# A change to a kernel

A Trainium2 kernel in raw Bass. Each change is traced through the code before it is run; then its result is given, and at the end why.

## The inputs

From the reference program:

~~~python
kernel_name = 'mk_prb_d1_jaxref_r8_ddfff2'
_drawn_inputs = setup_inputs
def setup_inputs(seed: int=0):
    np.random.seed(seed)
    _w = jnp.asarray
    def _L0_attn_setup():
        import jax, jax.numpy as jnp
        import numpy as np
        D_MODEL = 128
        N_HEADS = 16
        HEAD_DIM = D_MODEL // N_HEADS
        ROPE_BASE = 10000.0
        def _rope(q, k):
            S, Dh = (q.shape[1], q.shape[-1])
            inv_freq = 1.0 / ROPE_BASE ** (jnp.arange(0, Dh, 2, dtype=jnp.float32) / Dh)
            t = jnp.arange(S, dtype=jnp.float32)
            freqs = jnp.outer(t, inv_freq)
            emb = jnp.concatenate([freqs, freqs], axis=-1)
            cos = jnp.cos(emb)[None, :, None, :]
            sin = jnp.sin(emb)[None, :, None, :]
            def rotate_half(v):
                v1, v2 = (v[..., :Dh // 2], v[..., Dh // 2:])
                return jnp.concatenate([-v2, v1], axis=-1)
            return (q * cos + rotate_half(q) * sin, k * cos + rotate_half(k) * sin)
        key = jax.random.key(seed)
        ks = jax.random.split(key, 5)
        B, S = (1, 512)
        scale = 1.0 / np.sqrt(D_MODEL)
        x = jax.random.normal(ks[0], (B, S, D_MODEL), dtype=jnp.float32)
        Wq = jax.random.normal(ks[1], (D_MODEL, D_MODEL), dtype=jnp.float32) * scale
        Wk = jax.random.normal(ks[2], (D_MODEL, D_MODEL), dtype=jnp.float32) * scale
        Wv = jax.random.normal(ks[3], (D_MODEL, D_MODEL), dtype=jnp.float32) * scale
        Wo = jax.random.normal(ks[4], (D_MODEL, D_MODEL), dtype=jnp.float32) * scale
        return {'x': x, 'Wq': Wq, 'Wk': Wk, 'Wv': Wv, 'Wo': Wo}
    _L0_attn_in = _L0_attn_setup()
    def _L0_ffn_setup():
        import jax, jax.numpy as jnp
        import numpy as np
        B, N, C, F, E, K = (2, 256, 128, 512, 8, 2)
        key = jax.random.key(seed)
        k = jax.random.split(key, 6)
        xavier1 = float(np.sqrt(6.0 / (C + F)))
        xavier2 = float(np.sqrt(6.0 / (F + C)))
        return {'x': jax.random.normal(k[0], (B, N, C), dtype=jnp.float32), 'router_w': jax.random.normal(k[1], (E, C), dtype=jnp.float32) * 0.01, 'w1': jax.random.uniform(k[2], (E, F, C), dtype=jnp.float32, minval=-xavier1, maxval=xavier1), 'b1': jnp.zeros((E, F), dtype=jnp.float32), 'w2': jax.random.uniform(k[3], (E, C, F), dtype=jnp.float32, minval=-xavier2, maxval=xavier2), 'b2': jnp.zeros((E, C), dtype=jnp.float32)}
    _L0_ffn_in = _L0_ffn_setup()
    _d = {'L0_attn_x': _L0_attn_in['x'], 'L0_attn_Wq': _L0_attn_in['Wq'], 'L0_attn_Wk': _L0_attn_in['Wk'], 'L0_attn_Wv': _L0_attn_in['Wv'], 'L0_attn_Wo': _L0_attn_in['Wo'], 'L0_ffn_router_w': _L0_ffn_in['router_w'], 'L0_ffn_w1': _L0_ffn_in['w1'], 'L0_ffn_b1': _L0_ffn_in['b1'], 'L0_ffn_w2': _L0_ffn_in['w2'], 'L0_ffn_b2': _L0_ffn_in['b2']}
    _x0 = _d['L0_attn_x']
    _d['L0_attn_x'] = jax.random.normal(jax.random.fold_in(jax.random.key(seed), 1), (4, 1024, 128), dtype=_x0.dtype)
    del _x0
    return _d
def setup_inputs(seed=0):
    import zlib
    import numpy as np
    out = dict(_drawn_inputs(seed))
    spreads = {'L0_ffn_b1': (0.0, 0.1), 'L0_ffn_b2': (0.0, 0.1)}
    factors = {}
    for name, (base, spread) in spreads.items():
        noise = np.random.default_rng([zlib.crc32(name.encode()), seed]).standard_normal(out[name].shape)
        drawn = base * np.exp(spread * noise) if base else spread * noise
        out[name] = jnp.asarray(drawn.astype(out[name].dtype))
    for name, factor in factors.items():
        out[name] = (out[name] * factor).astype(out[name].dtype)
    return out
~~~

## The kernel

This version passes the check below. Parts that the changes do not touch are left out, as marked.

~~~python
from contextlib import ExitStack
import concourse.bass as bass
from concourse import mybir
F32 = mybir.dt.float32
BF16 = mybir.dt.bfloat16
ACT = mybir.ActivationFunctionType
ALU = mybir.AluOpType
AX_X = mybir.AxisListType.X
P = 128
B, S, C = 4, 1024, 128
T = S // P
NT = B * T
H, DH = 16, 8
HG = 4
G = H // HG
UNITS = B * G
E, F = 8, 512
FC = F // P
HALF = 512
PARTS = 3
KROWS = PARTS * PARTS * DH
KALL = KROWS + 2
SCALE = DH ** -0.5
BIG = 1e30
EPS = 1e-5
class Steps:
    def __init__(self, eng, sem, base=0):
        self.eng, self.sem, self.base, self.n = eng, sem, base, 0
    def done(self, ins):
        ins.then_inc(self.sem, 1)
        self.n += 1
    def settle(self):
        self.eng.wait_ge(self.sem, self.base + self.n)
def past(n):
    return not (isinstance(n, int) and n == 0)
def max_items():
    items = [(0, [0, 1, 2, 3], P), (1, [0, 1, 2, 3], 2 * P)]
    items += [(qb, hs, HALF) for qb in (2, 3) for hs in ([0, 1], [2, 3])]
    items += [(qb, [h], 2 * HALF) for qb in range(4, T) for h in range(HG)]
    return items
def attention_steps():
    return [(c, kb, max(0, kb - 4 * c) * P) for c in range(2) for kb in range(4 * c + 4)]
def block_program(nc, x, wq, wqs, wk, wks, wv, wo, router, w1, b1, w2, b2, cos_t, sin_t, consts, out,
                  parts_d, heads_d):
    ctx = ExitStack()
    with ctx:
        def sb(name, shape, dt=F32):
            return ctx.enter_context(nc.sbuf_tensor(name, shape, dt))
        def psum(name, shape):
            return ctx.enter_context(nc.psum_tensor(name, shape, F32))
        def sem(name):
            return ctx.enter_context(nc.semaphore(name))
        ITEMS, STEPS = max_items(), attention_steps()
        NI, NS = len(ITEMS), len(STEPS)
        MI = NI + 1
        W_END = 8
# ... lines 57 to 60 left out
        xnT = sb("xnT", [P, S])
        xnT_all = sb("xnT_all", [P, B * S])
        tq = sb("tq", [P, S])
        tk = sb("tk", [P, S])
        qr = sb("qr", [P, S])
        kr = sb("kr", [P, S])
        qsplit = sb("qsplit", [P, PARTS, S], BF16)
        ksplit = sb("ksplit", [P, PARTS, S], BF16)
        cos_s = sb("cos_s", [P, S])
        sin_s = sb("sin_s", [P, S])
# ... lines 71 to 73 left out
        v_all = sb("v_all", [P, UNITS, T, HG * DH])
        logits = sb("logits", [P, NT, E])
        r_a = sb("r_a", [P, NT, E])
        r_b = sb("r_b", [P, NT, E])
        one1 = sb("one1", [P, NT, E])
        one2 = sb("one2", [P, NT, E])
        gates = sb("gates", [P, NT, E])
        r_s = sb("r_s", [P, 4, NT])
# ... lines 82 to 87 left out
        qstk = [sb(f"qstk{i}", [KALL, HG, S], BF16) for i in range(2)]
        kstk = [sb(f"kstk{i}", [KALL, HG, S], BF16) for i in range(2)]
        probs = [sb(f"probs{i}", [P, HG, HALF]) for i in range(3)]
        vst = [sb(f"vst{i}", [P, T, HG, 32]) for i in range(2)]
        oraw = [sb(f"oraw{i}", [P, HALF]) for i in range(2)]
        mx = [sb(f"mx{i}", [P, HG, T]) for i in range(2)]
        mneg = [sb(f"mneg{i}", [P, P], BF16) for i in range(2)]
        mrow = [sb(f"mrow{i}", [2 * HG * T, P], BF16) for i in range(2)]
        w1_s = [sb(f"w1_s{i}", [P, F]) for i in range(2)]
        w2_s = [sb(f"w2_s{i}", [P, FC, C]) for i in range(2)]
        b1_s = sb("b1_s", [P, E, FC])
        hid = sb("hid", [P, FC, HALF])
        b2_blk = sb("b2_blk", [P, NT // 2, C])
        gT = sb("gT", [P, 2, P])
        bank = ctx.enter_context(nc.psum_tensor("bank", [P, 8, HALF], F32))
        pair = [bank[:, 2 * i:2 * i + 2, :].rearrange("p a b -> p (a b)") for i in range(4)]
        st = [bank[:, i, :] for i in range(3)]
        pv = bank[:, 3, :]
        ms = [pair[2], pair[3]]
# ... lines 107 to 115 left out
        mrow_stored = [sem(f"mrow_stored{i}") for i in range(2)]
        stack_loaded = [sem(f"stack_loaded{i}") for i in range(2)]
# ... lines 118 to 121 left out
        LN = 3
        def st_of(n):
            return st[n % 3]
        def item_slots(j):
            lo, hi = j * NI // W_END, (j + 1) * NI // W_END
            return range(lo, hi) if j < W_END else ()
        @block.sync
        def _(sp):
# ... lines 130 to 134 left out
            for tab, src in ((cos_s, cos_t), (sin_s, sin_t)):
                for h in range(H):
                    sp.dma_start(tab[h * DH:(h + 1) * DH, :], src).then_inc(s["tab_loaded"], 16)
            sp.wait_ge(s["x_loaded"], 16)
            for b in range(1, B):
                sp.dma_start(x_all[:, b * T:(b + 1) * T, :],
                             x[b * S:(b + 1) * S, :].rearrange("(t p) c -> p t c", p=P)).then_inc(s["x_loaded"], 16)
                sp.wait_ge(s["x_loaded"], 16 * (b + 1))
            sp.dma_start(b1_s[:], b1).then_inc(s["ffn_b_loaded"], 16)
            sp.wait_ge(s["ones_ready"], 1)
            for t in range(NT // 2):
                sp.dma_start(b2_blk[t * E:(t + 1) * E, t, :], b2).then_inc(s["ffn_b_loaded"], 16)
            def sequence(b):
                for n, (ready, tile) in enumerate(((s["q_split"], qsplit), (s["k_split"], ksplit))):
                    sp.wait_ge(ready, b + 1)
                    sp.dma_start(parts_d[n, :, bass.ds(b * G, G), :, :].rearrange("a g r s -> (g r) a s"),
                                 tile[:]).then_inc(s["scratch_written"], 16)
# ... lines 152 to 155 left out
            def load_stacks(u, par):
                for a in range(PARTS):
                    for r in range(PARTS):
                        at = (a * PARTS + r) * DH
                        for n, stk, part in ((0, qstk[par], a), (1, kstk[par], r)):
                            src = parts_d[n, part, bass.ds(u, 1), :, :]
                            sp.dma_start(stk[at:at + DH, :, :], src.rearrange("o (h d) s -> (o d) h s", d=DH)
                                         ).then_inc(stack_loaded[par], 16)
            def store_max_rows(u, par):
                sp.wait_ge(s["scores_read"], (u + 1) * MI)
                for n in range(2):
                    sp.dma_start(qstk[par][KROWS + n:KROWS + n + 1, :, :].rearrange("o h (t q) -> o (h t) q", q=P),
                                 mrow[par][n * HG * T:(n + 1) * HG * T, :]).then_inc(mrow_stored[par], 16)
            def store_heads(u, c):
                sp.wait_ge(s["heads_copied"], 2 * u + c + 1)
                for h in range(HG):
                    sp.dma_start(heads_d[bass.ds(u, 1), h, :, c * HALF:(c + 1) * HALF].rearrange("u r q -> (u r) q"),
                                 oraw[c][32 * h:32 * h + DH + 1, :]).then_inc(heads_stored[c], 16)
            def unit(i, j, last=False):
                u = 2 * i + j
                nxt = (1 - j)
                if not last:
                    if past(u):
                        sp.wait_ge(s["scoresT_made"], u * (NS * HG))
                    load_stacks(u + 1, nxt)
                store_heads(u, 0)
                if not last:
                    store_max_rows(u + 1, nxt)
                store_heads(u, 1)
            def load_expert(e):
                sp.dma_start(w1_s[e % 2][:], w1[e]).then_inc(w1_loaded[e % 2], 16)
                sp.dma_start(w2_s[e % 2][:], w2[e]).then_inc(w1_loaded[e % 2], 16)
            load_expert(0)
            load_expert(1)
            load_stacks(0, 0)
            store_max_rows(0, 0)
            unit(0, 0)
            unit(0, 1)
            with sp.Fori(1, UNITS // 2 - 1) as i:
                unit(i, 0)
                unit(i, 1)
            unit(UNITS // 2 - 1, 0)
            unit(UNITS // 2 - 1, 1, last=True)
# ... lines 199 to 224 left out
        def _(pool):
            k = Steps(pool, s["pool_step"])
            for i in range(2):
                k.done(pool.memset(kstk[i][64:KALL, :, :], 1.0))
                k.settle()
            k.done(pool.memset(b2_blk[:], 0.0))
            k.settle()
            pool.sem_inc(s["ones_ready"], 1)
# ... lines 233 to 247 left out
            def sequence(b):
                pool.wait_ge(s["xnT_ready"], b + 1)
                pool.tensor_copy(xnT_all[:, bass.ds(b * S, S)], xnT[:]).then_inc(s["xnT_kept"], 1)
            sequence(0)
            with pool.Fori(1, B) as b:
                sequence(b)
            def stage_v(u, par):
                pool.tensor_copy(vst[par][:, :, :, 0:DH],
                                 v_all[:, bass.ds(u, 1), :, :].rearrange("p o t (h d) -> p (o t) h d", d=DH)
                                 ).then_inc(s["v_staged"], 1)
            def unit(u, par, first, last):
                if not last:
                    if not first:
                        pool.wait_ge(s["probs_used"], u * NS)
                    stage_v(u + 1, 1 - par)
                for n, (c, kb, q0) in enumerate(STEPS):
                    if kb >= 4 * c:
                        pool.wait_ge(s["probs_made"], (u * NS + n + 1) * HG)
                        pool.sem_inc(s["diag_seen"], 1)
                        t = probs[n % 3][:, :, q0:q0 + P]
                        pool.affine_select(out=t, in_=t, compare_op=ALU.is_ge, fill=0.0, base=0,
                                           pattern=[[0, HG], [1, P]], channel_multiplier=-1
                                           ).then_inc(s["diag_masked"], 1)
            pool.wait_ge(s["v_copied"], B)
            stage_v(0, 0)
            unit(0, 0, True, False)
            unit(1, 1, False, False)
            with pool.Fori(1, UNITS // 2 - 1) as i:
                unit(2 * i, 0, False, False)
                unit(2 * i + 1, 1, False, False)
            unit(UNITS - 2, 0, False, False)
            unit(UNITS - 1, 1, False, True)
        @block.scalar
        def _(act):
            act.wait_ge(s["consts_ready"], 1)
            def sequence(b):
                act.wait_ge(s["ln_centered"], b + 1)
                nc.scalar.activation(sq[:], xc[:], ACT.Square).then_inc(s["ln_squared"], 1)
                act.wait_ge(s["ln_varsum"], b + 1)
                nc.scalar.activation(stat[:, 2, :], stat[:, 1, :], ACT.Sqrt, bias=eps_s[:], scale=1.0 / C
                                     ).then_inc(s["ln_std"], 1)
# ... lines 289 to 310 left out
            with act.Fori(1, B) as b:
                sequence(b)
            act.wait_ge(s["rt_shifted"], 1)
            nc.scalar.activation(r_b[:], r_a[:], ACT.Exp).then_inc(s["rt_exped"], 1)
            def unit(u, lead):
                for n, (c, kb, q0) in enumerate(STEPS):
                    if n >= 3 or not lead:
                        act.wait_ge(s["probs_used"], u * NS + n - 2)
                    for h in range(HG):
                        at = n * HG + h
                        act.wait_ge(s["scoresT_made"], u * (NS * HG) + at + 1)
                        nc.scalar.activation(probs[n % 3][:, h, q0:HALF], st_of(at)[:, 0:HALF - q0], ACT.Exp,
                                             scale=SCALE).then_inc(s["probs_made"], 1)
# ... lines 324 to 329 left out
                def chunk(i, e=e):
                    n = e * (NT // 4) + i
                    if past(n):
                        act.wait_ge(s["y_made"], n)
                    for f in range(FC):
                        act.wait_ge(s["hid_made"], n * FC + f + 1)
                        nc.scalar.activation(hid[:, f, :], bank[:, f, :], ACT.Relu, bias=b1_s[:, e, f:f + 1]
                                             ).then_inc(s["hid_ready"], 1)
# ... lines 338 to 342 left out
        def _(dve):
# ... lines 344 to 393 left out
            k = Steps(dve, s["rt_step"])
            def wide(col):
                return r_s[:, col, :].unsqueeze(2).broadcast_to([P, NT, E])
            em = em8.unsqueeze(1).broadcast_to([P, NT, E])
            dve.wait_ge(s["logits_copied"], B)
            k.done(v.reduce_max(r_s[:, 0, :], logits[:], AX_X))
            k.settle()
            v.tensor_tensor(r_a[:], logits[:], wide(0), ALU.subtract).then_inc(s["rt_shifted"], 1)
            dve.wait_ge(s["rt_exped"], 1)
            k.done(v.reduce_sum(r_s[:, 1, :], r_b[:], AX_X))
            k.settle()
# ... lines 405 to 407 left out
            for col, one in ((2, one1), (3, one2)):
# ... lines 409 to 411 left out
                k.done(v.tensor_tensor(r_a[:], r_b[:], wide(col), ALU.is_equal))
                k.settle()
                k.done(v.tensor_tensor(r_a[:], r_a[:], em, ALU.mult))
                k.settle()
                k.done(v.tensor_reduce(r_s[:, 1, :], r_a[:], AX_X, ALU.min))
# ... lines 417 to 429 left out
            k.done(v.tensor_tensor(gates[:], one1[:], wide(2), ALU.mult))
            k.done(v.tensor_tensor(r_b[:], one2[:], wide(3), ALU.mult))
            k.settle()
            v.tensor_tensor(gates[:], gates[:], r_b[:], ALU.add).then_inc(s["gates_ready"], 1)
            dve.wait_ge(s["consts_ready"], 1)
            def read_item(u, par, n):
                qb, hs, step = ITEMS[n]
                w = (qb + 1) * P
                at = ms[(par * MI + n) % 2]
                dve.wait_ge(s["scores_made"], u * MI + n + 1)
                src = at[:, 0:w] if len(hs) == 1 else at[:, 0:len(hs) * step].rearrange(
                    "p (h w) -> p h w", w=step)[:, :, 0:w]
                v.reduce_max(mx[par][:, hs[0]:hs[-1] + 1, qb], src, AX_X).then_inc(s["scores_read"], 1)
            def split_max(u, par):
                dve.wait_ge(s["scores_read"], u * MI + NI)
                m = mx[par][:].rearrange("p h t -> p (h t)")
                w = HG * T
                v.tensor_scalar(mneg[par][:, 0:w], m, -1.0, None, ALU.mult).then_inc(s["mneg_ready"], 1)
                dve.wait_ge(s["mneg_ready"], 2 * u + 1)
                v.scalar_tensor_tensor(mneg[par][:, w:2 * w], m, -1.0, mneg[par][:, 0:w], ALU.mult, ALU.subtract
                                       ).then_inc(s["mneg_ready"], 1)
            def copy_rows(u, par, seen):
                dve.wait_ge(s["scores_made"], u * MI + MI)
                if seen:
                    dve.wait_ge(mrow_stored[par], 16 * u if par == 0 else 16 * (u - 1))
                src = ms[(par * MI + NI) % 2][0:2 * HG * T, 0:P // 2].bitcast(BF16)
                dve.wait_ge(s["mneg_ready"], 2 * u + 2)
                v.tensor_copy(mrow[par][:], src).then_inc(s["scores_read"], 1)
            def heads_out(u, c, first):
                dve.wait_ge(s["probs_used"], u * NS + (4, NS)[c])
                if not first:
                    dve.wait_ge(heads_stored[c], 64 * u)
                v.tensor_copy(oraw[c][:], pv).then_inc(s["heads_copied"], 1)
            def unit(u, par, first, last):
                for j in range(NS):
                    if not last:
                        for n in item_slots(j):
                            read_item(u + 1, 1 - par, n)
                        if j == W_END - 1:
                            split_max(u + 1, 1 - par)
                        if j == W_END:
                            copy_rows(u + 1, 1 - par, not (first and par == 0))
                    if j == 3:
                        heads_out(u, 0, first and par == 0)
                    if j == NS - 1:
                        heads_out(u, 1, first and par == 0)
# ... lines 476 to 478 left out
            copy_rows(0, 0, False)
            unit(0, 0, True, False)
            unit(1, 1, True, False)
            with dve.Fori(1, UNITS // 2 - 1) as i:
                unit(2 * i, 0, False, False)
                unit(2 * i + 1, 1, False, False)
            unit(UNITS - 2, 0, False, False)
            unit(UNITS - 1, 1, False, True)
            for e in range(E):
                def chunk(i, e=e):
                    n = e * (NT // 4) + i
                    dve.wait_ge(s["y_made"], n + 1)
                    if past(n):
                        dve.wait_ge(s["y_added"], n * 4)
                    for t in range(4):
                        xt = x_all[:, bass.ds(i * 4 + t, 1), :].rearrange("p o c -> p (o c)")
                        v.scalar_tensor_tensor(xt, bank[:, 4, t * C:(t + 1) * C],
                                               gates[:, bass.ds(i * 4 + t, 1), e], xt, ALU.mult, ALU.add
                                               ).then_inc(s["y_added"], 1)
# ... lines 498 to 502 left out
            v.tensor_copy(gT[:].rearrange("p a b -> p (a b)"), bank[:, 5, 0:2 * P]).then_inc(s["gT_copied"], 1)
# ... lines 504 to 517 left out
        def _(pe):
# ... lines 519 to 521 left out
            def sequence(b):
# ... lines 523 to 543 left out
                for t in range(T):
                    last = mm(pair[2][:, t * E:(t + 1) * E], xnT[:, t * P:(t + 1) * P], w_router[:],
                              start=True, stop=True)
                last.then_inc(s["logits_made"], 1)
            sequence(0)
            with pe.Fori(1, B) as b:
                sequence(b)
            def score_item(u, par, n):
                qb, hs, step = ITEMS[n]
                w = (qb + 1) * P
                at = ms[(par * MI + n) % 2]
                if not (isinstance(u, int) and u * MI + n < 2):
                    pe.wait_ge(s["scores_read"], u * MI + n - 1)
                for i, h in enumerate(hs):
                    lhsT = qstk[par][0:KROWS, h, qb * P:(qb + 1) * P]
                    for k0 in range(0, w, HALF):
                        k1 = min(w, k0 + HALF)
                        mm(at[:, i * step + k0:i * step + k1], lhsT, kstk[par][0:KROWS, h, k0:k1],
                           start=True, stop=k1 < w)
                    last = mm(at[:, i * step + qb * P:i * step + w], ident_b[:], mask_b[:], start=False, stop=True)
                last.then_inc(s["scores_made"], 1)
            def turn_max(u, par):
                pe.wait_ge(s["mneg_ready"], 2 * u + 2)
                pe.wait_ge(s["scores_read"], u * MI + NI - 1)
                nc.tensor.transpose(ms[(par * MI + NI) % 2][:, 0:P // 2].bitcast(BF16), mneg[par][:],
                                    ident_b[:]).then_inc(s["scores_made"], 1)
            def scores(u, par, n, first):
                c, kb, q0 = STEPS[n]
                for h in range(HG):
                    at = n * HG + h
                    if not (first and at < 3):
                        pe.wait_ge(s["probs_made"], u * (NS * HG) + at - 2)
                    mm(st_of(at)[:, 0:HALF - q0], kstk[par][:, h, kb * P:(kb + 1) * P],
                       qstk[par][:, h, c * HALF + q0:(c + 1) * HALF], start=True, stop=True
                       ).then_inc(s["scoresT_made"], 1)
            def products(u, par, n, first):
                c, kb, q0 = STEPS[n]
                if n == 0:
                    pe.wait_ge(s["v_staged"], u + 1)
                if kb == 0 and not (first and c == 0):
                    pe.wait_ge(s["heads_copied"], 2 * u + c)
                pe.wait_ge(s["probs_made"], u * (NS * HG) + (n + 1) * HG)
                if kb >= 4 * c:
                    pe.wait_ge(s["diag_masked"], u * 8 + c * 4 + (kb - 4 * c) + 1)
                for h in range(HG):
                    last = mm(pv[32 * h:32 * h + 32, q0:HALF], vst[par][:, kb, h, :], probs[n % 3][:, h, q0:HALF],
                              start=kb == 0, stop=kb == 4 * c + 3)
                last.then_inc(s["probs_used"], 1)
                if kb == 4 * c + 3:
                    return True
            LEAD = 2
            def unit(u, par, first, last):
                for j in range(NS):
                    if j < NS - LEAD:
                        scores(u, par, j + LEAD, False)
                    elif not last:
                        if j == NS - LEAD:
                            pe.wait_ge(mrow_stored[1 - par], mrow_count(u + 1, 1 - par))
                        scores(u + 1, 1 - par, j + LEAD - NS, False)
                    if not last:
                        if j == 0:
                            pe.wait_ge(stack_loaded[1 - par], stack_count(u + 1, 1 - par))
                        for n in item_slots(j):
                            score_item(u + 1, 1 - par, n)
                        if j == W_END:
                            turn_max(u + 1, 1 - par)
                    products(u, par, j, first)
            def mrow_count(u, par):
                return 16 * (u + 2) if par == 0 else 16 * (u + 1)
            def stack_count(u, par):
                n = 16 * 2 * PARTS * PARTS // 2
                return n * (u + 2) if par == 0 else n * (u + 1)
# ... lines 616 to 619 left out
            pe.wait_ge(s["consts_ready"], 1)
            pe.wait_ge(stack_loaded[0], stack_count(0, 0))
            for n in range(NI):
                score_item(0, 0, n)
            turn_max(0, 0)
            pe.wait_ge(mrow_stored[0], mrow_count(0, 0))
            for n in range(LEAD):
                scores(0, 0, n, True)
            unit(0, 0, True, False)
            unit(1, 1, False, False)
            with pe.Fori(1, UNITS // 2 - 1) as i:
                unit(2 * i, 0, False, False)
                unit(2 * i + 1, 1, False, False)
            unit(UNITS - 2, 0, False, False)
            unit(UNITS - 1, 1, False, True)
            pe.wait_ge(s["heads_copied"], 2 * UNITS)
            for e in range(E):
                pe.wait_ge(w1_loaded[e % 2], 32 * (e // 2 + 1))
                def chunk(i, e=e):
                    n = e * (NT // 4) + i
                    for f in range(FC):
                        mm(bank[:, f, :], w1_s[e % 2][:, f * P:(f + 1) * P], xnT_all[:, bass.ds(i * HALF, HALF)],
                           start=True, stop=True).then_inc(s["hid_made"], 1)
                    pe.wait_ge(s["hid_ready"], (n + 1) * FC)
                    if past(n):
                        pe.wait_ge(s["y_added"], n * 4)
                    for t in range(4):
                        for f in range(FC):
                            last = mm(bank[:, 4, t * C:(t + 1) * C], hid[:, f, t * P:(t + 1) * P],
                                      w2_s[e % 2][:, f, :], start=f == 0, stop=f == FC - 1)
                    last.then_inc(s["y_made"], 1)
# ... lines 651 to 676 left out
def kernel(L0_attn_x, L0_attn_Wq, L0_attn_Wk, L0_attn_Wv, L0_attn_Wo, L0_ffn_router_w, L0_ffn_w1, L0_ffn_b1,
# ... lines 678 to 706 left out
    args = [nc.dram_tensor(f"in_{n}", a.shape, mybir.dt.from_np(a.dtype), kind="ExternalInput").ap()
            for n, a in arrays.items()]
    args.append(nc.dram_tensor("out_0", (B * S, C), F32, kind="ExternalOutput").ap())
    args.append(nc.dram_tensor("parts_d", (2, PARTS, UNITS, HG * DH, S), BF16, kind="Internal").ap())
    args.append(nc.dram_tensor("heads_d", (UNITS, HG, DH + 1, S), F32, kind="Internal").ap())
# ... lines 712 to 715 left out
~~~

## The check

Each version is built for the chip and then run in the instruction-level simulator with its race detector on. The run must end, and the outputs must be finite and agree with the reference within bounds. A version can fail by a data race, a semaphore race, a deadlock, NaN or inf, wrong values, a read of memory that it has not written, or a refusal by the build. The simulator fills memory that was never written with NaN and refuses most reads of bytes that still belong to an earlier tile. The race detector takes semaphore waits and drains, with what follows from them, as order. Queue order serves between TensorE's matmuls and transposes, except in the row-tile case below; on another engine it does not order a compute instruction's write after an earlier compute instruction's read, whatever the distance. It also counts as data races, when nothing orders them, two engines on one PSUM bank and 32-partition quadrant, reads included; two matmuls from different row tiles of one tiling mode into one bank and quadrant; and two Pool instructions in which different Q7 cores both read or both write the same 16 partitions, the cores being counted from each operand's start partition. A wait on an engine's compute instruction covers its earlier compute instructions. Most reads of SBUF or PSUM bytes last written under another tensor's name are refused, padding included.

## Change 1, to the kernel above

~~~diff
--- before.py
+++ after.py
@@ -33,6 +33,16 @@
         self.eng.wait_ge(self.sem, self.base + self.n)
 def past(n):
     return not (isinstance(n, int) and n == 0)
+def more(u, n):
+    return not isinstance(u, int) or u + n < UNITS
+def all_units(eng, unit):
+    for r in range(G):
+        unit(r, r)
+    with eng.Fori(1, B - 1) as b:
+        for r in range(G):
+            unit(b * G + r, r)
+    for r in range(G):
+        unit(UNITS - G + r, r)
 def max_items():
     items = [(0, [0, 1, 2, 3], P), (1, [0, 1, 2, 3], 2 * P)]
     items += [(qb, hs, HALF) for qb in (2, 3) for hs in ([0, 1], [2, 3])]
@@ -40,6 +50,24 @@
     return items
 def attention_steps():
     return [(c, kb, max(0, kb - 4 * c) * P) for c in range(2) for kb in range(4 * c + 4)]
+def plan_items(items, steps, first, turn):
+    cols = [HG * (HALF - q0) for _, _, q0 in steps]
+    ns = len(steps)
+    places = [(2, j) for j in range(first, ns)] + [(1, j) for j in range(turn)]
+    act = [HG * 190 + cols[(j + 2) % ns] / 1.2 for j in range(ns)]
+    room = [1.25 * act[j] - cols[(j + 2) % ns] / 2.4 - cols[j] / 2.2 for _, j in places]
+    room = [max(r, 0.0) for r in room]
+    weight = [len(hs) * ((qb + 1) * P + P) for qb, hs, _ in items]
+    plan = [[] for _ in steps]
+    n, spent, total, given = 0, 0.0, float(sum(weight)), 0.0
+    for (ahead, j), r in zip(places, room):
+        given += r / sum(room) * total
+        while n < len(items) and spent + weight[n] / 2 <= given + 1e-6:
+            plan[j].append((ahead, n))
+            spent += weight[n]
+            n += 1
+    assert n == len(items)
+    return plan
 def block_program(nc, x, wq, wqs, wk, wks, wv, wo, router, w1, b1, w2, b2, cos_t, sin_t, consts, out,
                   parts_d, heads_d):
     ctx = ExitStack()
@@ -53,7 +81,6 @@
         ITEMS, STEPS = max_items(), attention_steps()
         NI, NS = len(ITEMS), len(STEPS)
         MI = NI + 1
-        W_END = 8
         x_all = sb("x_all", [P, NT, C])
         xn = sb("xn", [P, T, C])
         xc = sb("xc", [P, T, C])
@@ -66,17 +93,17 @@
         kr = sb("kr", [P, S])
         qsplit = sb("qsplit", [P, PARTS, S], BF16)
         ksplit = sb("ksplit", [P, PARTS, S], BF16)
-        cos_s = sb("cos_s", [P, S])
-        sin_s = sb("sin_s", [P, S])
+        tabs = sb("tabs", [P, 2, S])
+        cos_s, sin_s = tabs[:, 0, :], tabs[:, 1, :]
         w_proj = sb("w_proj", [P, 6, C])
         w_router = sb("w_router", [P, E])
         stat = sb("stat", [P, 4, T])
         v_all = sb("v_all", [P, UNITS, T, HG * DH])
         logits = sb("logits", [P, NT, E])
-        r_a = sb("r_a", [P, NT, E])
+        r_a = xnT[:, 0 * NT * E:1 * NT * E].rearrange("p (t e) -> p t e", e=E)
         r_b = sb("r_b", [P, NT, E])
-        one1 = sb("one1", [P, NT, E])
-        one2 = sb("one2", [P, NT, E])
+        one1 = xnT[:, 1 * NT * E:2 * NT * E].rearrange("p (t e) -> p t e", e=E)
+        one2 = xnT[:, 2 * NT * E:3 * NT * E].rearrange("p (t e) -> p t e", e=E)
         gates = sb("gates", [P, NT, E])
         r_s = sb("r_s", [P, 4, NT])
         const_s = sb("const_s", [P, 2 * P + E])
@@ -85,20 +112,20 @@
         ident_b = sb("ident_b", [P, P], BF16)
         mask_b = sb("mask_b", [P, P], BF16)
         eps_s = sb("eps_s", [P, 1])
-        qstk = [sb(f"qstk{i}", [KALL, HG, S], BF16) for i in range(2)]
-        kstk = [sb(f"kstk{i}", [KALL, HG, S], BF16) for i in range(2)]
+        qstk = [sb(f"qstk{i}", [KALL, HG, S], BF16) for i in range(4)]
+        kstk = [sb(f"kstk{i}", [KALL, HG, S], BF16) for i in range(4)]
         probs = [sb(f"probs{i}", [P, HG, HALF]) for i in range(3)]
         vst = [sb(f"vst{i}", [P, T, HG, 32]) for i in range(2)]
-        oraw = [sb(f"oraw{i}", [P, HALF]) for i in range(2)]
+        oraw = [qsplit[:].rearrange("p a s -> p (a s)").bitcast(F32)[:, i * HALF:(i + 1) * HALF] for i in range(2)]
         mx = [sb(f"mx{i}", [P, HG, T]) for i in range(2)]
         mneg = [sb(f"mneg{i}", [P, P], BF16) for i in range(2)]
         mrow = [sb(f"mrow{i}", [2 * HG * T, P], BF16) for i in range(2)]
-        w1_s = [sb(f"w1_s{i}", [P, F]) for i in range(2)]
-        w2_s = [sb(f"w2_s{i}", [P, FC, C]) for i in range(2)]
+        w1_s = [tq[:, 0:F], tk[:, 0:F]]
+        w2_s = [t[:, 0:F].rearrange("p (f c) -> p f c", c=C) for t in (qr, kr)]
         b1_s = sb("b1_s", [P, E, FC])
-        hid = sb("hid", [P, FC, HALF])
-        b2_blk = sb("b2_blk", [P, NT // 2, C])
-        gT = sb("gT", [P, 2, P])
+        hid = tabs[:].rearrange("p a (b q) -> p (a b) q", q=HALF)
+        b2_blk = v_all[:].rearrange("p u t e -> p (u t e)")[:, 0:NT // 2 * C].rearrange("p (t c) -> p t c", c=C)
+        gT = ksplit[:].rearrange("p a s -> p (a s)").bitcast(F32)[:, 0:2 * P].rearrange("p (a b) -> p a b", b=P)
         bank = ctx.enter_context(nc.psum_tensor("bank", [P, 8, HALF], F32))
         pair = [bank[:, 2 * i:2 * i + 2, :].rearrange("p a b -> p (a b)") for i in range(4)]
         st = [bank[:, i, :] for i in range(3)]
@@ -114,7 +141,7 @@
         rec_ready att_ready proj_made out_ready out_stored xnT_kept""".split()
         s = {n: sem(n) for n in names}
         mrow_stored = [sem(f"mrow_stored{i}") for i in range(2)]
-        stack_loaded = [sem(f"stack_loaded{i}") for i in range(2)]
+        stack_loaded = [sem(f"stack_loaded{i}") for i in range(4)]
         heads_stored = [sem(f"heads_stored{i}") for i in range(2)]
         w1_loaded = [sem(f"w1_loaded{i}") for i in range(2)]
         heads_loaded = [sem(f"heads_loaded{i}") for i in range(2)]
@@ -122,9 +149,8 @@
         LN = 3
         def st_of(n):
             return st[n % 3]
-        def item_slots(j):
-            lo, hi = j * NI // W_END, (j + 1) * NI // W_END
-            return range(lo, hi) if j < W_END else ()
+        FIRST, TURN = 8, 7
+        plan = plan_items(ITEMS, STEPS, FIRST, TURN)
         @block.sync
         def _(sp):
             sp.dma_start(const_s[:], consts).then_inc(s["const_loaded"], 16)
@@ -141,9 +167,6 @@
                              x[b * S:(b + 1) * S, :].rearrange("(t p) c -> p t c", p=P)).then_inc(s["x_loaded"], 16)
                 sp.wait_ge(s["x_loaded"], 16 * (b + 1))
             sp.dma_start(b1_s[:], b1).then_inc(s["ffn_b_loaded"], 16)
-            sp.wait_ge(s["ones_ready"], 1)
-            for t in range(NT // 2):
-                sp.dma_start(b2_blk[t * E:(t + 1) * E, t, :], b2).then_inc(s["ffn_b_loaded"], 16)
             def sequence(b):
                 for n, (ready, tile) in enumerate(((s["q_split"], qsplit), (s["k_split"], ksplit))):
                     sp.wait_ge(ready, b + 1)
@@ -165,37 +188,33 @@
                 sp.wait_ge(s["scores_read"], (u + 1) * MI)
                 for n in range(2):
                     sp.dma_start(qstk[par][KROWS + n:KROWS + n + 1, :, :].rearrange("o h (t q) -> o (h t) q", q=P),
-                                 mrow[par][n * HG * T:(n + 1) * HG * T, :]).then_inc(mrow_stored[par], 16)
+                                 mrow[par % 2][n * HG * T:(n + 1) * HG * T, :]).then_inc(mrow_stored[par % 2], 16)
             def store_heads(u, c):
                 sp.wait_ge(s["heads_copied"], 2 * u + c + 1)
                 for h in range(HG):
                     sp.dma_start(heads_d[bass.ds(u, 1), h, :, c * HALF:(c + 1) * HALF].rearrange("u r q -> (u r) q"),
                                  oraw[c][32 * h:32 * h + DH + 1, :]).then_inc(heads_stored[c], 16)
-            def unit(i, j, last=False):
-                u = 2 * i + j
-                nxt = (1 - j)
-                if not last:
+            def unit(u, r):
+                if more(u, 3):
                     if past(u):
                         sp.wait_ge(s["scoresT_made"], u * (NS * HG))
-                    load_stacks(u + 1, nxt)
+                    load_stacks(u + 3, (r + 3) % 4)
                 store_heads(u, 0)
-                if not last:
-                    store_max_rows(u + 1, nxt)
+                if more(u, 1):
+                    store_max_rows(u + 1, (r + 1) % 4)
                 store_heads(u, 1)
             def load_expert(e):
                 sp.dma_start(w1_s[e % 2][:], w1[e]).then_inc(w1_loaded[e % 2], 16)
                 sp.dma_start(w2_s[e % 2][:], w2[e]).then_inc(w1_loaded[e % 2], 16)
             load_expert(0)
             load_expert(1)
-            load_stacks(0, 0)
+            for u in range(3):
+                load_stacks(u, u)
             store_max_rows(0, 0)
-            unit(0, 0)
-            unit(0, 1)
-            with sp.Fori(1, UNITS // 2 - 1) as i:
-                unit(i, 0)
-                unit(i, 1)
-            unit(UNITS // 2 - 1, 0)
-            unit(UNITS // 2 - 1, 1, last=True)
+            all_units(sp, unit)
+            sp.wait_ge(s["ones_ready"], 1)
+            for t in range(NT // 2):
+                sp.dma_start(b2_blk[t * E:(t + 1) * E, t, :], b2).then_inc(s["ffn_b_loaded"], 16)
             for e in range(2, E):
                 sp.wait_ge(s["y_made"], B * 2 * (e - 1))
                 load_expert(e)
@@ -224,12 +243,9 @@
         @block.gpsimd
         def _(pool):
             k = Steps(pool, s["pool_step"])
-            for i in range(2):
+            for i in range(4):
                 k.done(pool.memset(kstk[i][64:KALL, :, :], 1.0))
                 k.settle()
-            k.done(pool.memset(b2_blk[:], 0.0))
-            k.settle()
-            pool.sem_inc(s["ones_ready"], 1)
             for i in range(2):
                 k.done(pool.memset(mneg[i][:], 0.0))
                 k.settle()
@@ -255,11 +271,11 @@
                 pool.tensor_copy(vst[par][:, :, :, 0:DH],
                                  v_all[:, bass.ds(u, 1), :, :].rearrange("p o t (h d) -> p (o t) h d", d=DH)
                                  ).then_inc(s["v_staged"], 1)
-            def unit(u, par, first, last):
-                if not last:
-                    if not first:
+            def unit(u, r):
+                if more(u, 1):
+                    if past(u):
                         pool.wait_ge(s["probs_used"], u * NS)
-                    stage_v(u + 1, 1 - par)
+                    stage_v(u + 1, (r + 1) % 2)
                 for n, (c, kb, q0) in enumerate(STEPS):
                     if kb >= 4 * c:
                         pool.wait_ge(s["probs_made"], (u * NS + n + 1) * HG)
@@ -270,13 +286,9 @@
                                            ).then_inc(s["diag_masked"], 1)
             pool.wait_ge(s["v_copied"], B)
             stage_v(0, 0)
-            unit(0, 0, True, False)
-            unit(1, 1, False, False)
-            with pool.Fori(1, UNITS // 2 - 1) as i:
-                unit(2 * i, 0, False, False)
-                unit(2 * i + 1, 1, False, False)
-            unit(UNITS - 2, 0, False, False)
-            unit(UNITS - 1, 1, False, True)
+            all_units(pool, unit)
+            pool.wait_ge(s["v_staged"], UNITS)
+            pool.memset(b2_blk, 0.0).then_inc(s["ones_ready"], 1)
         @block.scalar
         def _(act):
             act.wait_ge(s["consts_ready"], 1)
@@ -311,7 +323,7 @@
             with act.Fori(1, B) as b:
                 sequence(b)
             act.wait_ge(s["rt_shifted"], 1)
-            nc.scalar.activation(r_b[:], r_a[:], ACT.Exp).then_inc(s["rt_exped"], 1)
+            nc.scalar.activation(r_b[:], r_a, ACT.Exp).then_inc(s["rt_exped"], 1)
             def unit(u, lead):
                 for n, (c, kb, q0) in enumerate(STEPS):
                     if n >= 3 or not lead:
@@ -398,7 +410,7 @@
             dve.wait_ge(s["logits_copied"], B)
             k.done(v.reduce_max(r_s[:, 0, :], logits[:], AX_X))
             k.settle()
-            v.tensor_tensor(r_a[:], logits[:], wide(0), ALU.subtract).then_inc(s["rt_shifted"], 1)
+            v.tensor_tensor(r_a, logits[:], wide(0), ALU.subtract).then_inc(s["rt_shifted"], 1)
             dve.wait_ge(s["rt_exped"], 1)
             k.done(v.reduce_sum(r_s[:, 1, :], r_b[:], AX_X))
             k.settle()
@@ -409,11 +421,11 @@
                 k.settle()
                 k.done(v.reduce_max(r_s[:, col, :], r_b[:], AX_X))
                 k.settle()
-                k.done(v.tensor_tensor(r_a[:], r_b[:], wide(col), ALU.is_equal))
-                k.settle()
-                k.done(v.tensor_tensor(r_a[:], r_a[:], em, ALU.mult))
-                k.settle()
-                k.done(v.tensor_reduce(r_s[:, 1, :], r_a[:], AX_X, ALU.min))
+                k.done(v.tensor_tensor(r_a, r_b[:], wide(col), ALU.is_equal))
+                k.settle()
+                k.done(v.tensor_tensor(r_a, r_a, em, ALU.mult))
+                k.settle()
+                k.done(v.tensor_reduce(r_s[:, 1, :], r_a, AX_X, ALU.min))
                 k.settle()
                 k.done(v.tensor_tensor(one[:], em, wide(1), ALU.is_equal))
                 if col == 2:
@@ -427,63 +439,61 @@
                 k.settle()
                 k.done(v.tensor_tensor(r_s[:, col, :], r_s[:, col, :], r_s[:, 1, :], ALU.mult))
             k.settle()
-            k.done(v.tensor_tensor(gates[:], one1[:], wide(2), ALU.mult))
-            k.done(v.tensor_tensor(r_b[:], one2[:], wide(3), ALU.mult))
+            k.done(v.tensor_tensor(gates[:], one1, wide(2), ALU.mult))
+            k.done(v.tensor_tensor(r_b[:], one2, wide(3), ALU.mult))
             k.settle()
             v.tensor_tensor(gates[:], gates[:], r_b[:], ALU.add).then_inc(s["gates_ready"], 1)
             dve.wait_ge(s["consts_ready"], 1)
-            def read_item(u, par, n):
+            def read_item(u, r, n):
                 qb, hs, step = ITEMS[n]
                 w = (qb + 1) * P
-                at = ms[(par * MI + n) % 2]
+                at = ms[(r * MI + n) % 2]
                 dve.wait_ge(s["scores_made"], u * MI + n + 1)
                 src = at[:, 0:w] if len(hs) == 1 else at[:, 0:len(hs) * step].rearrange(
                     "p (h w) -> p h w", w=step)[:, :, 0:w]
-                v.reduce_max(mx[par][:, hs[0]:hs[-1] + 1, qb], src, AX_X).then_inc(s["scores_read"], 1)
-            def split_max(u, par):
+                v.reduce_max(mx[r % 2][:, hs[0]:hs[-1] + 1, qb], src, AX_X).then_inc(s["scores_read"], 1)
+            def split_max(u, r):
                 dve.wait_ge(s["scores_read"], u * MI + NI)
-                m = mx[par][:].rearrange("p h t -> p (h t)")
+                m = mx[r % 2][:].rearrange("p h t -> p (h t)")
                 w = HG * T
-                v.tensor_scalar(mneg[par][:, 0:w], m, -1.0, None, ALU.mult).then_inc(s["mneg_ready"], 1)
+                neg = mneg[r % 2]
+                v.tensor_scalar(neg[:, 0:w], m, -1.0, None, ALU.mult).then_inc(s["mneg_ready"], 1)
                 dve.wait_ge(s["mneg_ready"], 2 * u + 1)
-                v.scalar_tensor_tensor(mneg[par][:, w:2 * w], m, -1.0, mneg[par][:, 0:w], ALU.mult, ALU.subtract
+                v.scalar_tensor_tensor(neg[:, w:2 * w], m, -1.0, neg[:, 0:w], ALU.mult, ALU.subtract
                                        ).then_inc(s["mneg_ready"], 1)
-            def copy_rows(u, par, seen):
+            def copy_rows(u, r):
                 dve.wait_ge(s["scores_made"], u * MI + MI)
-                if seen:
-                    dve.wait_ge(mrow_stored[par], 16 * u if par == 0 else 16 * (u - 1))
-                src = ms[(par * MI + NI) % 2][0:2 * HG * T, 0:P // 2].bitcast(BF16)
                 dve.wait_ge(s["mneg_ready"], 2 * u + 2)
-                v.tensor_copy(mrow[par][:], src).then_inc(s["scores_read"], 1)
-            def heads_out(u, c, first):
+                if not isinstance(u, int) or u >= 2:
+                    dve.wait_ge(mrow_stored[r % 2], 16 * u if r % 2 == 0 else 16 * (u - 1))
+                src = ms[(r * MI + NI) % 2][0:2 * HG * T, 0:P // 2].bitcast(BF16)
+                v.tensor_copy(mrow[r % 2][:], src).then_inc(s["scores_read"], 1)
+            def heads_out(u, c):
                 dve.wait_ge(s["probs_used"], u * NS + (4, NS)[c])
-                if not first:
+                if past(u):
                     dve.wait_ge(heads_stored[c], 64 * u)
-                v.tensor_copy(oraw[c][:], pv).then_inc(s["heads_copied"], 1)
-            def unit(u, par, first, last):
+                v.tensor_copy(oraw[c], pv).then_inc(s["heads_copied"], 1)
+            def unit(u, r):
                 for j in range(NS):
-                    if not last:
-                        for n in item_slots(j):
-                            read_item(u + 1, 1 - par, n)
-                        if j == W_END - 1:
-                            split_max(u + 1, 1 - par)
-                        if j == W_END:
-                            copy_rows(u + 1, 1 - par, not (first and par == 0))
+                    for ahead, n in plan[j]:
+                        if more(u, ahead):
+                            read_item(u + ahead, (r + ahead) % 4, n)
+                    if j == TURN - 1 and more(u, 1):
+                        split_max(u + 1, (r + 1) % 4)
+                    if j == TURN and more(u, 1):
+                        copy_rows(u + 1, (r + 1) % 4)
                     if j == 3:
-                        heads_out(u, 0, first and par == 0)
+                        heads_out(u, 0)
                     if j == NS - 1:
-                        heads_out(u, 1, first and par == 0)
+                        heads_out(u, 1)
             for n in range(NI):
                 read_item(0, 0, n)
             split_max(0, 0)
-            copy_rows(0, 0, False)
-            unit(0, 0, True, False)
-            unit(1, 1, True, False)
-            with dve.Fori(1, UNITS // 2 - 1) as i:
-                unit(2 * i, 0, False, False)
-                unit(2 * i + 1, 1, False, False)
-            unit(UNITS - 2, 0, False, False)
-            unit(UNITS - 1, 1, False, True)
+            copy_rows(0, 0)
+            for j in range(FIRST, NS):
+                for _, n in plan[j]:
+                    read_item(1, 1, n)
+            all_units(dve, unit)
             for e in range(E):
                 def chunk(i, e=e):
                     n = e * (NT // 4) + i
@@ -500,7 +510,7 @@
                 with dve.Fori(int(e == 0), NT // 4) as i:
                     chunk(i)
             dve.wait_ge(s["gT_made"], 1)
-            v.tensor_copy(gT[:].rearrange("p a b -> p (a b)"), bank[:, 5, 0:2 * P]).then_inc(s["gT_copied"], 1)
+            v.tensor_copy(gT.rearrange("p a b -> p (a b)"), bank[:, 5, 0:2 * P]).then_inc(s["gT_copied"], 1)
             for b in range(B):
                 o, d = (xc, sq)[b % 2], (xn, hid)[b % 2]
                 o2 = o[:].rearrange("p t c -> p (t c)")
@@ -548,71 +558,70 @@
             sequence(0)
             with pe.Fori(1, B) as b:
                 sequence(b)
-            def score_item(u, par, n):
+            def score_item(u, r, n):
                 qb, hs, step = ITEMS[n]
                 w = (qb + 1) * P
-                at = ms[(par * MI + n) % 2]
+                at = ms[(r * MI + n) % 2]
                 if not (isinstance(u, int) and u * MI + n < 2):
                     pe.wait_ge(s["scores_read"], u * MI + n - 1)
                 for i, h in enumerate(hs):
-                    lhsT = qstk[par][0:KROWS, h, qb * P:(qb + 1) * P]
+                    lhsT = qstk[r][0:KROWS, h, qb * P:(qb + 1) * P]
                     for k0 in range(0, w, HALF):
                         k1 = min(w, k0 + HALF)
-                        mm(at[:, i * step + k0:i * step + k1], lhsT, kstk[par][0:KROWS, h, k0:k1],
+                        mm(at[:, i * step + k0:i * step + k1], lhsT, kstk[r][0:KROWS, h, k0:k1],
                            start=True, stop=k1 < w)
                     last = mm(at[:, i * step + qb * P:i * step + w], ident_b[:], mask_b[:], start=False, stop=True)
                 last.then_inc(s["scores_made"], 1)
-            def turn_max(u, par):
+            def turn_max(u, r):
                 pe.wait_ge(s["mneg_ready"], 2 * u + 2)
                 pe.wait_ge(s["scores_read"], u * MI + NI - 1)
-                nc.tensor.transpose(ms[(par * MI + NI) % 2][:, 0:P // 2].bitcast(BF16), mneg[par][:],
+                nc.tensor.transpose(ms[(r * MI + NI) % 2][:, 0:P // 2].bitcast(BF16), mneg[r % 2][:],
                                     ident_b[:]).then_inc(s["scores_made"], 1)
-            def scores(u, par, n, first):
+            def score(u, r, n, h):
                 c, kb, q0 = STEPS[n]
-                for h in range(HG):
-                    at = n * HG + h
-                    if not (first and at < 3):
-                        pe.wait_ge(s["probs_made"], u * (NS * HG) + at - 2)
-                    mm(st_of(at)[:, 0:HALF - q0], kstk[par][:, h, kb * P:(kb + 1) * P],
-                       qstk[par][:, h, c * HALF + q0:(c + 1) * HALF], start=True, stop=True
-                       ).then_inc(s["scoresT_made"], 1)
-            def products(u, par, n, first):
+                at = n * HG + h
+                if not (isinstance(u, int) and u * NS * HG + at < 3):
+                    pe.wait_ge(s["probs_made"], u * (NS * HG) + at - 2)
+                mm(st_of(at)[:, 0:HALF - q0], kstk[r][:, h, kb * P:(kb + 1) * P],
+                   qstk[r][:, h, c * HALF + q0:(c + 1) * HALF], start=True, stop=True
+                   ).then_inc(s["scoresT_made"], 1)
+            def products(u, r, n):
                 c, kb, q0 = STEPS[n]
                 if n == 0:
                     pe.wait_ge(s["v_staged"], u + 1)
-                if kb == 0 and not (first and c == 0):
+                if kb == 0 and (c or past(u)):
                     pe.wait_ge(s["heads_copied"], 2 * u + c)
                 pe.wait_ge(s["probs_made"], u * (NS * HG) + (n + 1) * HG)
                 if kb >= 4 * c:
                     pe.wait_ge(s["diag_masked"], u * 8 + c * 4 + (kb - 4 * c) + 1)
                 for h in range(HG):
-                    last = mm(pv[32 * h:32 * h + 32, q0:HALF], vst[par][:, kb, h, :], probs[n % 3][:, h, q0:HALF],
+                    last = mm(pv[32 * h:32 * h + 32, q0:HALF], vst[r % 2][:, kb, h, :], probs[n % 3][:, h, q0:HALF],
                               start=kb == 0, stop=kb == 4 * c + 3)
                 last.then_inc(s["probs_used"], 1)
-                if kb == 4 * c + 3:
-                    return True
             LEAD = 2
-            def unit(u, par, first, last):
+            def unit(u, r):
                 for j in range(NS):
-                    if j < NS - LEAD:
-                        scores(u, par, j + LEAD, False)
-                    elif not last:
-                        if j == NS - LEAD:
-                            pe.wait_ge(mrow_stored[1 - par], mrow_count(u + 1, 1 - par))
-                        scores(u + 1, 1 - par, j + LEAD - NS, False)
-                    if not last:
-                        if j == 0:
-                            pe.wait_ge(stack_loaded[1 - par], stack_count(u + 1, 1 - par))
-                        for n in item_slots(j):
-                            score_item(u + 1, 1 - par, n)
-                        if j == W_END:
-                            turn_max(u + 1, 1 - par)
-                    products(u, par, j, first)
-            def mrow_count(u, par):
-                return 16 * (u + 2) if par == 0 else 16 * (u + 1)
-            def stack_count(u, par):
-                n = 16 * 2 * PARTS * PARTS // 2
-                return n * (u + 2) if par == 0 else n * (u + 1)
+                    ahead, n = divmod(j + LEAD, NS)
+                    todo = [(u + a, (r + a) % 4, m) for a, m in plan[j] if more(u, a)]
+                    if ahead and n == 0 and more(u, 1):
+                        pe.wait_ge(mrow_stored[(r + 1) % 2], mrow_count(u + 1, r + 1))
+                    if j == FIRST and more(u, 2):
+                        pe.wait_ge(stack_loaded[(r + 2) % 4], stack_count(u + 2, (r + 2) % 4))
+                    for h in range(HG):
+                        if more(u, ahead):
+                            score(u + ahead, (r + ahead) % 4, n, h)
+                        if h and todo:
+                            score_item(*todo.pop(0))
+                    for item in todo:
+                        score_item(*item)
+                    if j == TURN and more(u, 1):
+                        turn_max(u + 1, (r + 1) % 4)
+                    products(u, r, j)
+            def mrow_count(u, r):
+                return 16 * (u + 2 - r % 2)
+            def stack_count(u, r):
+                n = 16 * 2 * PARTS * PARTS
+                return (n // 4) * (u - r + 4)
             pe.wait_ge(s["v_copied"], B)
             pe.wait_ge(s["logits_copied"], B)
             pe.wait_ge(s["k_used"], B)
@@ -622,16 +631,15 @@
             for n in range(NI):
                 score_item(0, 0, n)
             turn_max(0, 0)
+            pe.wait_ge(stack_loaded[1], stack_count(1, 1))
+            for j in range(FIRST, NS):
+                for _, n in plan[j]:
+                    score_item(1, 1, n)
             pe.wait_ge(mrow_stored[0], mrow_count(0, 0))
             for n in range(LEAD):
-                scores(0, 0, n, True)
-            unit(0, 0, True, False)
-            unit(1, 1, False, False)
-            with pe.Fori(1, UNITS // 2 - 1) as i:
-                unit(2 * i, 0, False, False)
-                unit(2 * i + 1, 1, False, False)
-            unit(UNITS - 2, 0, False, False)
-            unit(UNITS - 1, 1, False, True)
+                for h in range(HG):
+                    score(0, 0, n, h)
+            all_units(pe, unit)
             pe.wait_ge(s["heads_copied"], 2 * UNITS)
             for e in range(E):
                 pe.wait_ge(w1_loaded[e % 2], 32 * (e // 2 + 1))
~~~

### Trace

1. Hunks in order.
 - Helpers: `more`, `all_units` (units 0..3, `Fori(1, 3)`, units 12..15), and `plan_items`, which spreads max items over steps.
 - Buffers: `tabs` holds cos/sin. `r_a`, `one1`, `one2` become views of `xnT`; `oraw` of `qsplit`; `w1_s`/`w2_s` of `tq`, `tk`, `qr`, `kr`; `hid` of `tabs`; `b2_blk` of `v_all`; `gT` of `ksplit`. `qstk`/`kstk` go from 2 to 4 slots, and `stack_loaded` from 2 to 4 semaphores.
 - SP: the `b2` loads and the `ones_ready` wait move behind the attention units; stacks are loaded three units ahead.
 - Pool: four `kstk` memsets; the `b2_blk` memset and `ones_ready` move to the end.
 - ACT: `r_a` without `[:]`.
 - DVE: router operands on the views; items by plan; `mx`, `mneg`, `mrow` by `r % 2`.
 - PE: items interleaved with scores; new counts for stacks, and `mrow_count` rewritten with the same values.

2. Space. Each stack is HG*S*2 = 8192 bytes per partition, and four more are added: 32768. Removed: `r_a`/`one1`/`one2` 3072, `oraw` 4096, `w1_s` 4096, `w2_s` 4096, `hid` 8192, `b2_blk` 8192, `gT` 1024, total 32768. `tabs` equals the two old tables. The net change is zero.

3. View shapes. `qsplit` gives 3072 bf16 = 1536 fp32, and `oraw` takes 1024. `tabs` regroups 2x1024 into 4x512. `v_all` has 16*8*32 = 4096 fp32, and `b2_blk` takes 2048. `xnT` has 1024 columns and three views of 256 fit. All are contiguous and aligned, and Pool touches no PSUM.

4. Item order. NI = 2+4+16 = 22, MI = 23. The places are (2,8)..(2,11), then (1,0)..(1,6). Unit u+2 begins in steps 8..11 of unit u and ends in steps 0..6 of unit u+1; its turn is step 7. The last place gives the whole total, so all 22 items are placed. Items of u+1 and its turn precede those of u+2, so `scores_made` and `scores_read` grow in one sequence. The half is (r*23+n)%2, and 4*23 is even, so r and u agree. `score_item` waits u*23+n-1, which is the read of the item two back. The halves are banks 4-5 and 6-7, apart from `st` (0-2) and `pv` (3).

5. Do PE and DVE lock up? At step 3 DVE reads plan[3], then `heads_out` waits products(3). PE issues the plan[3] items before products(3), and these need only reads that DVE makes before `heads_out`. At step 6 DVE splits; at step 7 PE waits `mneg_ready` 2u+2, transposes, and DVE copies. At step 10 PE waits the rows of u+1, for which SP needs only `heads_copied` 2u+1 (DVE step 3) and the step-7 copy. At step 11 DVE reads its items before waiting for products(11), which follows them on PE. No cycle.

6. Stack slots. SP at unit u loads u+3 into slot (u-1)%4 after `scoresT_made` u*48, all scores of unit u-1. Unit 0 loads slot 3, which is new; unit 1 loads unit 4 into slot 0 after 48; unit 12 loads unit 15; unit 13 stops. `stack_count` is 72*(u-r+4): u=2 gives 288, u=4 gives 576, u=15 gives 1152, for 18 DMAs of 16 each per load. `mrow_count`: u=0 gives 32, u=1 gives 32, u=2 gives 64. Right.

7. `mx` and `mneg` reuse on DVE itself. Reads of u+2 write `mx[u%2]` at step 8 of unit u. The earlier reads by `split_max(u)` are covered by `dve.wait_ge(s["mneg_ready"], 2 * u + 2)` in `copy_rows(u)`. The PE read of `mneg` is covered by `scores_made` u*MI+MI. `mrow` waits 16u or 16(u-1) from unit 2 on. Ordered.

8. The removed SP wait on `ones_ready` also ordered load_stacks (rows 0..71) after the memset of `kstk[i][64:KALL]`. What replaces it? ACT waits `consts_ready` before its first sequence, its work leads to the splits, and SP waits `q_split`/`k_split`. Where `consts_ready` is raised is left out. DVE waits on it before it writes `mneg`, which Pool memsets after `kstk`, so it very probably comes later in Pool's setup. This looks ordered, without proof.

9. `b2_blk` over `v_all`. Pool waits `v_staged` 16, so every read of `v_all` is complete; it memsets, raises `ones_ready`, and SP loads `b2`. SP reaches that wait after all units, which Pool also finishes without needing the FFN. No deadlock. The `ffn_b_loaded` waits are left out.

10. `oraw` over `qsplit`: the last reader is the `parts_d` store. `heads_out(0,0)` follows products, those follow loaded stacks, and the loads must follow `scratch_written` (the wait is left out). The expert loads into `tq`..`kr` follow SP's waits on both splits for b=3; the readers before the splits are partly left out, but the splits are the end of that chain. `hid` and `gT` are written far later, behind the same chain.

11. `r_a` over `xnT`. Who reads `xnT` last? PE for `logits_made`, and Pool: `pool.tensor_copy(xnT_all[:, bass.ds(b * S, S)], xnT[:]).then_inc(s["xnT_kept"], 1)` after `xnT_ready` b+1. DVE's new write is `v.tensor_tensor(r_a, logits[:], wide(0), ALU.subtract)`, with `dve.wait_ge(s["logits_copied"], B)` and a settle on DVE's own semaphore in front. `logits_copied` 4 closes PE's reads, since the router matmuls feed it. Does it close Pool's?

12. By hand: in trip b=0 the copy raises `xnT_kept` to 1, and whoever overwrites `xnT` for b=1 must have it. Trip b=2 likewise raises it to 3, needed by b=3. For b=3 the copy raises it to 4, and no fifth `xnT` write exists to need it. PE's logits for b=3 depend on `xnT_ready` 4, as does Pool's copy: two consumers of one event, with no edge between them. DVE then writes columns 0..255 while Pool's copy reads 0..1023. Later `one1` and `one2` take 256..767.

13. Could another Pool signal carry the order to DVE? Pool's next increment is `v_staged`, seen by PE before products, hence by DVE only after the router. ACT's `rt_exped` comes after the first `r_a` write. The previous code needed no such edge: `r_a` had its own bytes, and `xnT_all` reaches the FFN through `v_staged`. The diff adds no wait on `xnT_kept`. An end-of-sequence wait for b+1 in the left-out DVE, ACT or PE lines could still close it; nothing printed does.

14. Consequence. In time Pool's copy probably ends while DVE is still rotating and splitting, so values would likely be right. The race detector, however, takes only waits and drains, with what follows from them, as order between engines, and cross-engine distance is none. The Trainium skill's big-picture page says engines are independent processors that synchronize only through semaphores.

15. Weighing. Schedule, slots, counts and space close. The `kstk` memset order rests on a hidden increment that most likely stands. The weakest place is the router's `r_a` write into `xnT` against Pool's fourth copy, for which the printed lines give no edge. The forecast is a data race there, with the hidden sequence lines as the main chance of a pass.

Verdict before the run: it fails with a data race (chance of passing: 37 in 100).

### Result

The version failed with a data race.

~~~text
RaceCondition: Single-core race (core 0)
WRITE(xnT) without proper synchronization with prior op READ(xnT) which is Pool instruction #21, but this WRITE is only synchronized with Pool instructions through #20.
Prior Instruction I-1015 :  PL TensorCopy out=[dt.float32@xnT_all_set:R[Pool_tmp_1020][[4096, 128], [1, 1024]]] in=[dt.float32@xnT_set:[[1024, 128], [1, 1024]]]  update:S[xnT_kept]++1
Current Instruction I-2285 : DVE TensorTensor wait:S[rt_step]>=1 out=[dt.float32@xnT_set:[[1024, 128], [1, 256]]] in=[dt.float32@logits_set:[[256, 128], [1, 256]], dt.float32@r_s_set:[[128, 128], [1, 32], [0, 8]]] op=AluOpType.subtract  update:S[rt_shifted]++1
~~~

## Trying a fix

Steps 11 to 13 found it: Pool instruction #21 is the fourth `xnT_kept` copy (I-1015), which reads 1024 columns. DVE I-2285, synchronized only through #20, writes `r_a` over 256 of them. A repair can make DVE wait for `xnT_kept` 4 before that write.

~~~diff
--- before.py
+++ after.py
@@ -409,4 +409,5 @@
             em = em8.unsqueeze(1).broadcast_to([P, NT, E])
             dve.wait_ge(s["logits_copied"], B)
+            dve.wait_ge(s["xnT_kept"], B)
             k.done(v.reduce_max(r_s[:, 0, :], logits[:], AX_X))
             k.settle()
~~~

The new wait puts all four Pool copies before DVE's first `r_a` write, and before `one1` and `one2`, which follow on DVE. Each sequence raises `xnT_kept` once, so 4 is reached, and Pool's copies need nothing from the router: no deadlock. No space or other count changes. The remaining risk is a second race behind this one, in the left-out readers of `tq` to `kr` or `tabs`, or in the final FFN lines. Chance of passing: 77 in 100.

The patched version passed the check.

The run confirms that waiting for `xnT_kept` 4 closes the race, and the check found no second fault behind it; the patched version was not run on a chip. The patch cures the fault: the write now truly follows the copy. It gives up only the overlap of DVE's router start with Pool's last copy, and keeps every view that the change made.

## Why change 1 failed

The deciding rule, that engines order each other only through semaphores, is in the Trainium skill's big-picture page; the check's text counts semaphore waits and drains, with what follows from them, as order between engines. Before the change, `sb("r_a", [P, NT, E])` gave the router its own bytes, so no such pair existed. On a chip the hazard is real: a late copy could put router values into `xnT_all`, which feeds the FFN. Whether timing ever allows that was not run.

The trace in hindsight. The forecast was right, and steps 11 to 13 decided it. The result settles the doubt of step 13: no left-out wait covers that copy.

Step 5 gives `mneg_ready` 2u+2 beside counts in the unit's own u. That is the count in the u of `turn_max`; the call at step 7 passes u+1, so in the unit's u the wait is for 2u+4. The conclusion of step 5 stands.

Steps 8, 9 and 10 rested in part on left-out lines; the patched version keeps those places, and the check found no race there.

To carry over. When a buffer is replaced by a view of an older tensor, list every instruction and DMA that still reads or writes the old bytes and find, for the last loop trip too, what orders each such access before the view's first write; between engines that is a semaphore wait, or a chain of waits and drains.
